# Running maximum of the attention logits taken once per block of four pairs instead of once per pair, across PE, ACT and DVE

A Trainium2 kernel in raw Bass, reviewed for correctness before it was run.

## The reference

~~~python
import numpy as np
import jax
import jax.numpy as jnp
def _softmax(x, axis=-1):
    return jax.nn.softmax(x, axis=axis)
def _gelu(x):
    return jax.nn.gelu(x, approximate=True)
def _silu(x):
    return jax.nn.silu(x)
def _sigmoid(x):
    return jax.nn.sigmoid(x)
def _layernorm(x, axis=-1, eps=1e-05):
    m = jnp.mean(x, axis=axis, keepdims=True)
    v = jnp.var(x, axis=axis, keepdims=True)
    return (x - m) / jnp.sqrt(v + eps)
def _scatter_add(tgt, idx, src, axis=0):
    return tgt.at[idx].add(src)
def _segment_sum(src, seg, n):
    return jax.ops.segment_sum(src, seg, n)
kernel_name = 'mk_gnn_resnorm_d1_gnn_r8_0c3a28'
def setup_inputs(seed: int=0):
    np.random.seed(seed)
    _w = jnp.asarray
    def _rec_inputs():
        import jax
        import jax.numpy as jnp
        _gk = jax.random.key(seed)
        x = -0.000202 + 1 * jax.random.normal(jax.random.fold_in(_gk, 1), (12500, 128), jnp.float32)
        src = jax.random.randint(jax.random.fold_in(_gk, 2), (200000,), 0, 12500, jnp.int32)
        dst = jnp.minimum((12500 * jax.random.uniform(jax.random.fold_in(_gk, 3), (200000,)) ** 2.0).astype(jnp.int32), 99999)
        _o = jnp.argsort(dst, stable=True)
        src = src[_o]
        dst = dst[_o]
        edge_attr_128 = 7.68618e-05 + 1.00005 * jax.random.normal(jax.random.fold_in(_gk, 11), (200000, 128), jnp.float32)
        return (x, src, dst, edge_attr_128)
    x, src, dst, edge_attr_128 = _rec_inputs()
    def _L0_gnn_setup():
        import jax, jax.numpy as jnp
        import numpy as np
        HIDDEN = 128
        HEADS = 8
        HEAD_DIM = HIDDEN // HEADS
        N_NODES = 6250
        N_EDGES = 62500
        key = jax.random.key(seed)
        ks = jax.random.split(key, 12)
        s = 1.0 / np.sqrt(HIDDEN)
        inp = {'edge_state': jax.random.normal(ks[0], (N_NODES, HIDDEN), jnp.float32), 'lg_edge_index': jax.random.randint(ks[1], (2, N_EDGES), 0, N_NODES, jnp.int64), 'angle_emb': jax.random.normal(ks[2], (N_EDGES, HIDDEN), jnp.float32), 'Wq': jax.random.normal(ks[3], (HIDDEN, HIDDEN), jnp.float32) * s, 'bq': jnp.zeros((HIDDEN,), jnp.float32), 'Wk': jax.random.normal(ks[4], (HIDDEN, HIDDEN), jnp.float32) * s, 'bk': jnp.zeros((HIDDEN,), jnp.float32), 'Wv': jax.random.normal(ks[5], (HIDDEN, HIDDEN), jnp.float32) * s, 'bv': jnp.zeros((HIDDEN,), jnp.float32), 'We': jax.random.normal(ks[6], (HIDDEN, HIDDEN), jnp.float32) * s, 'Wskip': jax.random.normal(ks[7], (HIDDEN, HIDDEN), jnp.float32) * s, 'bskip': jnp.zeros((HIDDEN,), jnp.float32), 'Wbeta': jax.random.normal(ks[8], (3 * HIDDEN, 1), jnp.float32) * s, 'ln_gamma': jnp.ones((HIDDEN,), jnp.float32), 'ln_beta': jnp.zeros((HIDDEN,), jnp.float32)}
        return inp
    _L0_gnn_all = _L0_gnn_setup()
    _L0_gnn_in = {k: v for k, v in _L0_gnn_all.items() if k in ('Wq', 'bq', 'Wk', 'bk', 'Wv', 'bv', 'We', 'Wskip', 'bskip', 'Wbeta', 'ln_gamma', 'ln_beta')}
    del _L0_gnn_all
    return {'x': x, 'src': src, 'dst': dst, 'edge_attr_128': edge_attr_128, 'L0_gnn_Wq': _L0_gnn_in['Wq'], 'L0_gnn_bq': _L0_gnn_in['bq'], 'L0_gnn_Wk': _L0_gnn_in['Wk'], 'L0_gnn_bk': _L0_gnn_in['bk'], 'L0_gnn_Wv': _L0_gnn_in['Wv'], 'L0_gnn_bv': _L0_gnn_in['bv'], 'L0_gnn_We': _L0_gnn_in['We'], 'L0_gnn_Wskip': _L0_gnn_in['Wskip'], 'L0_gnn_bskip': _L0_gnn_in['bskip'], 'L0_gnn_Wbeta': _L0_gnn_in['Wbeta'], 'L0_gnn_ln_gamma': _L0_gnn_in['ln_gamma'], 'L0_gnn_ln_beta': _L0_gnn_in['ln_beta']}
def reference(x, src, dst, edge_attr_128, L0_gnn_Wq, L0_gnn_bq, L0_gnn_Wk, L0_gnn_bk, L0_gnn_Wv, L0_gnn_bv, L0_gnn_We, L0_gnn_Wskip, L0_gnn_bskip, L0_gnn_Wbeta, L0_gnn_ln_gamma, L0_gnn_ln_beta):
    import jax
    import jax.numpy as jnp
    def _L0_gnn_ref(edge_state, lg_edge_index, angle_emb, Wq, bq, Wk, bk, Wv, bv, We, Wskip, bskip, Wbeta, ln_gamma, ln_beta):
        import jax, jax.numpy as jnp
        import numpy as np
        HIDDEN = 128
        HEADS = 8
        HEAD_DIM = HIDDEN // HEADS
        N_NODES = 6250
        N_EDGES = 62500
        N = edge_state.shape[0]
        H, D = (HEADS, HEAD_DIM)
        src = lg_edge_index[0]
        dst = lg_edge_index[1]
        q = (edge_state @ Wq + bq).reshape(N, H, D)
        k = (edge_state @ Wk + bk).reshape(N, H, D)
        v = (edge_state @ Wv + bv).reshape(N, H, D)
        e = (angle_emb @ We).reshape(-1, H, D)
        k_e = k[src] + e
        v_e = v[src] + e
        alpha = jnp.einsum('ehd,ehd->eh', q[dst], k_e) / jnp.sqrt(jnp.float32(D))
        m = jax.ops.segment_max(alpha, dst, num_segments=N)
        a = jnp.exp(alpha - m[dst])
        z = jax.ops.segment_sum(a, dst, num_segments=N)
        attn = a / z[dst]
        out = jax.ops.segment_sum(attn[:, :, None] * v_e, dst, num_segments=N)
        out = out.reshape(N, H * D)
        x_r = edge_state @ Wskip + bskip
        beta = jax.nn.sigmoid(jnp.concatenate([out, x_r, out - x_r], axis=-1) @ Wbeta)
        out = beta * x_r + (1.0 - beta) * out
        mu = jnp.mean(out, axis=-1, keepdims=True)
        var = jnp.mean(jnp.square(out - mu), axis=-1, keepdims=True)
        out = (out - mu) / jnp.sqrt(var + 1e-05) * ln_gamma + ln_beta
        return edge_state + jax.nn.relu(out)
    edge_index = jnp.stack([src, dst])
    x = _layernorm(x + _L0_gnn_ref(x, edge_index, edge_attr_128, L0_gnn_Wq, L0_gnn_bq, L0_gnn_Wk, L0_gnn_bk, L0_gnn_Wv, L0_gnn_bv, L0_gnn_We, L0_gnn_Wskip, L0_gnn_bskip, L0_gnn_Wbeta, L0_gnn_ln_gamma, L0_gnn_ln_beta), axis=-1)
    return x
_drawn_inputs = setup_inputs
def setup_inputs(seed=0):
    import zlib
    import numpy as np
    out = dict(_drawn_inputs(seed))
    spreads = {'L0_gnn_bq': (0.0, 0.386),
     'L0_gnn_bk': (0.0, 0.8),
     'L0_gnn_bv': (0.0, 0.1),
     'L0_gnn_bskip': (0.0, 0.1),
     'L0_gnn_ln_gamma': (1.0, 0.2),
     'L0_gnn_ln_beta': (0.0, 0.1)}
    factors = {}
    for name, (base, spread) in spreads.items():
        noise = np.random.default_rng([zlib.crc32(name.encode()), seed]).standard_normal(out[name].shape)
        drawn = base * np.exp(spread * noise) if base else spread * noise
        out[name] = jnp.asarray(drawn.astype(out[name].dtype))
    for name, factor in factors.items():
        out[name] = (out[name] * factor).astype(out[name].dtype)
    return out
~~~

## The kernel before

This version passed the check below.

Parts that the change does not touch are left out, as marked.

~~~python
import math
from contextlib import ExitStack
import concourse.bass as bass
from concourse import mybir
F32 = mybir.dt.float32
BF16 = mybir.dt.bfloat16
I32 = mybir.dt.int32
ALU = mybir.AluOpType
ACT = mybir.ActivationFunctionType
AX_X = mybir.AxisListType.X
RMAX = bass.bass_isa.ReduceOp.max
P = 128
H = 8
D = 16
C = H * D
N_NODES = 12500
N_EDGES = 200000
TILES_G = 4
EDGES_G = TILES_G * P
TILES_Q = 2 * TILES_G
PAIRS = 2 * -(-N_EDGES // (4 * EDGES_G))
GROUPS = 2 * PAIRS
TILES = GROUPS * TILES_G
EDGES = TILES * P
REAL_TILES = -(-N_EDGES // P)
REAL_GROUPS = -(-REAL_TILES // TILES_G)
BLOCKS = 99
ROWS = BLOCKS * P
OUT_BLOCKS = 98
AC = C + H
PAIR = TILES_Q * P
FP = PAIRS // 2
FK = GROUPS // FP
LAG = 4
EARLY_PAIRS = PAIRS - 8
KEPT = 112
EPS = 1e-5
RANGE = 60.0
BIG = 1e30
TB = 3
TSLOTS = 4
TAB_ROUNDS = BLOCKS // TB
Q_ROUNDS = 4
ROUND = 4
KVQ_DMAS = 6
W_DMAS = 6
ZERO_DMAS = 11
ZERO_W = BLOCKS * AC // ZERO_DMAS
UNITS = OUT_BLOCKS // 2
ALL_UNITS = UNITS + 2
UW = 2 * P
CG = C + 1
BIAS_K = 3
STAGES = ("xr", "seen", "gate", "keep", "mix", "inv1", "off1", "unit", "turn", "bend", "lift", "back", "rows", "spread", "inv2",
          "off2", "norm", "out")
DELTAS = (0, 1, 0, 1, 0, 1, 0, 1, 1, 1, 0, 2, 1, 0, 1, 0, 1, 1)
Q_UNITS = -(-ROWS // UW)
Q_AHEAD = 6
STEPS = PAIRS + 22
# ... lines 60 to 87 left out
def build(nc, xT, x, eaT, srcT, dstT, dst, edgeT, w, out):
    ctx = ExitStack()
    with ctx:
        def sb(name, shape, dt=F32):
            return ctx.enter_context(nc.sbuf_tensor(name, shape, dt))
        def ps(name, shape):
            return ctx.enter_context(nc.psum_tensor(name, shape, F32))
        def sem(name):
            return ctx.enter_context(nc.semaphore(name))
        kv_tab = nc.dram_tensor("kv_tab", (ROWS, 2 * C), F32).ap()
        q_tab = nc.dram_tensor("q_tab", (ROWS, C), F32).ap()
        sum_tab = nc.dram_tensor("sum_tab", (ROWS, AC), F32).ap()
        first_tab = nc.dram_tensor("first_tab", (GROUPS, AC), F32).ap()
        max_tab = nc.dram_tensor("max_tab", (ROWS, H), F32).ap()
        rel_row = nc.dram_tensor("rel_row", (1, EDGES), BF16).ap()
# ... lines 103 to 129 left out
        src_all = sb("src_all", [P, TILES], I32)
        dst_all = sb("dst_all", [P, TILES], I32)
        neg_rel = sb("neg_rel", [P, TILES])
        first = sb("first", [1, GROUPS])
        first_b = sb("first_b", [P, GROUPS])
        rel_rows = sb("rel_rows", [PAIRS // 2, 2 * PAIR], BF16)
        bad = sb("bad", [P, 4])
        bad_all = sb("bad_all", [P, 1])
        flag = sb("flag", [P, 1], I32)
        lows = sb("lows", [P, PAIRS])
        spread = sb("spread", [P, 4])
        wide = sb("wide", [P, 1], I32)
        kv = sb("kv", [P, 4, TILES_G, 2 * C])
        kv_spare = sb("kv_spare", [P, 2 * C])
        ea = sb("ea", [P, 2, 2 * EDGES_G])
        row_b = sb("row_b", [P, 2, 2 * EDGES_G], BF16)
        q_win = sb("q_win", [P, 4, C])
        hot_ne = sb("hot_ne", [P, 4, EDGES_G])
        dist_en = sb("dist_en", [P, 2, TILES_G, P], BF16)
# ... lines 149 to 384 left out
        G_OWN, G_EXP, G_WV, G_DVE = 4, 18, 20, 23
        H_DVE, H_ACT, H_PE = 15, 10, 3
        at, ready = plan()
        build = query_plan()
        SPOT_STEP = [t for t, us in at["xr"].items() if UNITS in us][0]
# ... lines 390 to 608 left out
        def _(pool):
# ... lines 610 to 676 left out
            with pool.If(general):
                def tile_rows(t):
                    pool.sem_inc(g_go, 1)
                    pool.tensor_copy(g_idx[:, 0:1], src_all[:, bass.ds(t, 1)]).then_inc(g_idx_ok, 1)
                    pool.tensor_copy(g_idx[:, 1:2], dst_all[:, bass.ds(t, 1)]).then_inc(g_idx_ok, 1)
                    pool.wait_ge(g_idx_ok, 2 * t + 2)
                    pool.sem_inc(g_go, 1)
# ... lines 684 to 708 left out
        def _(pe):
            pe.wait_ge(w_ok, 1)
            def table_step(r):
                pe.wait_ge(xt_ld[r % TSLOTS], 16 * (r // TSLOTS + 1))
                width = 3 * C if r < Q_ROUNDS else 2 * C
                for b in range(TB):
                    if r >= 2:
                        pe.wait_ge(tab_ev, (r - 2) * TB + b + 1)
                    pe.matmul(tab_banks[r % 2 * TB + b][:, 0:width], xt_buf[:, r % TSLOTS, b:TB * P:TB], w_kvq[:, 0:width],
                              start=True, stop=True).then_inc(tab_mm, 1)
            for r in range(5):
                table_step(r)
            pe.wait_ge(cast_ok, 1)
            pe.matmul(max_ps[:, 0:GROUPS], ones_f[:, :], first[:, :], start=True, stop=True).then_inc(first_mm, 1)
            for r in range(5, TAB_ROUNDS):
                table_step(r)
# ... lines 725 to 728 left out
            def biases_made():
                pe.wait_ge(wskip_ok, 2)
                pe.wait_ge(bias_ok, 7)
            def edge_part(q, par, u, i, first_use):
                g = 2 * q + u
                if u == 0:
# ... lines 735 to 741 left out
                mm.then_inc(e_ok, 1)
            def q_spread(q, par, u, i, first_use):
                g = 2 * q + u
                if u == 0:
                    pe.wait_ge(qw_ld[par], 32 * (i + 1))
                pe.wait_ge(hotne_ok, g + 1)
                if not first_use:
                    pe.wait_ge(prod_ok, g - 1)
                for t in range(TILES_G):
                    mm = pe.matmul(q_ps[u][:, t * P:(t + 1) * P], hot_ne[:, 2 * par + u, t * P:(t + 1) * P],
                                   q_win[:, 2 * par + u, :], start=True, stop=True)
                mm.then_inc(q_ok, 1)
            def top_row(q, par, copied=None):
                pe.wait_ge(top_ok, q + 1)
                if copied is not None:
                    pe.wait_ge(negp_ok, q)
                    pe.wait_ge(negm_ok, copied)
                pe.transpose(max_ps[0:1, 0:P], top[:, par:par + 1], ident[:, :]).then_inc(topT_ok, 1)
            def max_spread(q, par, read, copied=None):
                pe.wait_ge(max_ok, q + 2)
                pe.wait_ge(negp_ok, read)
                if copied is not None:
                    pe.wait_ge(negm_ok, copied)
                pe.matmul(neg_ps, ones_f[:, :], neg_max[:, par:par + 1], start=True, stop=True
                          ).then_inc(maxb_ok, 1)
            seen = {"xr": 0, "turn": 0, "back": 0, "query": 0}
            def make_queries(r):
                pe.wait_ge(xq_ld[r % 4], 16 * len(range(r, Q_AHEAD - 1, -4)))
                n = q_blocks(r)
                pe.matmul(xr_to[:, 0:n, 0:C], ones_b[:, :], bias3[:, CG:CG + C].unsqueeze(1).to_broadcast([BIAS_K, n, C]),
                          start=True, stop=False)
                for b in range(n):
                    mm = pe.matmul(xr_to[:, b, 0:C], xq[:, r % 4, b:n * P:n], w_kvq[:, 2 * C:3 * C], start=False,
# ... lines 775 to 777 left out
            def project(u, t):
# ... lines 779 to 781 left out
                else:
                    pe.wait_ge(spot_ev, u - UNITS + 1)
                pe.wait_ge(sums_ok, min(2 * t - 3, GROUPS))
                if u:
                    pe.wait_ge(xr_ev, u)
# ... lines 787 to 792 left out
            def turn_free(t):
                pe.wait_ge(sums_ok, min(2 * t - 2, GROUPS))
                if seen["turn"]:
                    pe.wait_ge(bend_ok, seen["turn"])
# ... lines 797 to 806 left out
            def turn_back(u, t):
# ... lines 808 to 816 left out
                seen["back"] = u + 1
            def node_sums(q, par, u, first_use=False):
                g = 2 * q + u
                s = 2 * par + u
# ... lines 821 to 840 left out
                pe.wait_ge(hoten_ok, g + 1)
                pe.wait_ge(denom_ok, q + 1)
                pe.wait_ge(wv_ok, g + 1)
                if not first_use:
                    pe.wait_ge(sums_ok, g - 1)
                for t in range(TILES_G):
                    mm = pe.matmul(sum_ps[u][:, 0:AC], hot_en[:, s, t, :], wv[:, s, t, :], start=(t == 0),
                                   stop=(t == TILES_G - 1))
                mm.then_inc(sum_ok, 1)
            def step(q, par, i, sums=True, first_use=False, last=False, top=True, spread=True):
                if sums:
                    for u in range(2):
                        node_sums(q - 1, 1 - par, u, first_use)
                if not last:
                    for u in range(2):
                        edge_part(q + 1, 1 - par, u, i + par, False)
                if not last:
                    for u in range(2):
                        q_spread(q + 1, 1 - par, u, i + par, False)
                if spread:
                    max_spread(q - LAG + 1, 1 - par, q - 1, q - LAG + 1)
                if top:
                    top_row(q - 1, 1 - par, min(max(q - LAG + 2, 1), PAIRS - LAG))
            with pe.If(grouped):
                for u in range(2):
                    edge_part(0, 0, u, 0, True)
                for u in range(2):
                    q_spread(0, 0, u, 0, True)
                for u in range(2):
                    edge_part(1, 1, u, 0, False)
                biases_made()
                top_row(0, 0)
                max_spread(0, 0, 1)
                for u in range(2):
                    q_spread(1, 1, u, 0, False)
                step(1, 1, 0, first_use=True, top=False, spread=False)
                step(2, 0, 1, spread=False)
                step(3, 1, 1, spread=False)
                for i in range(1, rounds - 1):
                    for k in range(ROUND):
                        step(ROUND * i + k, k % 2, (ROUND // 2) * i + k // 2)
                for q in range(PAIRS - ROUND, PAIRS):
                    step(q, q % 2, q // 2, last=q == PAIRS - 1, spread=q - LAG + 1 < PAIRS - LAG)
                for u in range(2):
                    node_sums(PAIRS - 1, 1, u)
                top_row(PAIRS - 1, 1, PAIRS - LAG)
                max_spread(PAIRS - 1, 1, PAIRS, PAIRS - LAG)
                def fix_sums():
                    pe.wait_ge(mask_ok, 2 * FK + 2)
                    pe.wait_ge(prod_ok, GROUPS)
                    pe.wait_ge(firsts_ok, 2)
                    for k in range(FK):
                        for m in range(FK):
                            mm = pe.matmul(q_ps[k // 2][0:FP, (k % 2) * AC:(k % 2 + 1) * AC], alike[:, m, k:GROUPS:FK],
                                           firsts[:, m, :], start=(m == 0), stop=(m == FK - 1))
                        mm.then_inc(fix_mm, 1)
# ... lines 897 to 920 left out
            with pe.If(general):
                with pe.Fori(0, TILES) as t:
                    pe.wait_ge(g_ld, 32 * t + 32)
                    pe.matmul(e_ps[0][:, 0:C], g_ea, we[:, :], start=True, stop=True).then_inc(g_pe, 1)
                    pe.wait_ge(g_dve, G_DVE * t + G_OWN)
                    for h in range(H):
# ... lines 927 to 929 left out
                    pe.wait_ge(g_dve, G_DVE * t + G_WV)
                    pe.matmul(sum_ps[0][:, 0:AC], g_same, g_wv, start=True, stop=True).then_inc(g_pe, 1)
                with pe.Fori(0, OUT_BLOCKS) as b:
                    pe.wait_ge(h_ld, 32 * b + 32)
                    pe.matmul(sum_ps[0][:, 0:CG], ones_b[:, :], bias3[:, 0:CG], start=True, stop=False)
                    pe.matmul(sum_ps[0][:, 0:CG], h_xt, wskip[:, :], start=False, stop=True).then_inc(h_pe, 1)
                    pe.wait_ge(h_act, H_ACT * b + 6)
                    pe.transpose(sum_ps[1][:, 0:P], h_mix, ident[:, :]).then_inc(h_pe, 1)
                    pe.wait_ge(h_dve, H_DVE * b + 12)
                    pe.transpose(e_ps[0][:, 0:C], h_bent, ident[:, :]).then_inc(h_pe, 1)
        @block.scalar
        def _(act):
            act.preload_act_table_set("natural_log_exp_and_others")
            act.wait_ge(dst_ld, 32)
            act.copy(first[:, :], dst_all[0:1, 0:TILES:TILES_G]).then_inc(cast_ok, 1)
            act.copy(dst_rows_f, dst_rows).then_inc(cast_ok, 1)
            act.copy(neg_rel[:, :], dst_all[:, :]).then_inc(cast_ok, 1)
            act.wait_ge(first_mm, 1)
            act.copy(first_b[:, :], max_ps[:, 0:GROUPS]).then_inc(cast_ok, 1)
            act.wait_ge(edge_ld, 16)
            act.copy(edge_f[:, :, :], edge_i[:, :, :]).then_inc(cast_ok, 1)
            act.wait_ge(eps_ok, 1)
            act.wait_ge(flag_ok, 1)
            grouped = act.value_load(flag[0:1, 0:1], min_val=0, max_val=1)
            act.wait_ge(iota_ok, 4)
            act.wait_ge(setup, 5)
            def edge_distance(q, u, first_use=False):
                g = 2 * q + u
                if not first_use:
                    act.wait_ge(hoten_ok, g - 1)
                for t in range(TILES_G):
                    last = act.activation(dist_en[:, u, t, :], iota_n[:, :], ACT.Abs,
                                          bias=neg_rel[:, bass.ds(g * TILES_G + t, 1)])
                last.then_inc(disten_ok, 1)
            def edge_one_hot(q, par, u, reuse):
                g = 2 * q + u
                act.wait_ge(disten_ok, g + 1)
                if reuse:
                    act.wait_ge(sum_ok, g - 3)
                act.activation(hot_en[:, 2 * par + u, :, :], dist_en[:, u, :, :], ACT.Relu, bias=1.0, scale=-1.0
                               ).then_inc(hoten_ok, 1)
            def maximum_out(m, cols):
                act.wait_ge(maxb_ok, m + 1)
                act.copy(used_b[:, cols], neg_ps).then_inc(negm_ok, 1)
            def weights(q, par, copies, reuse=True):
                act.wait_ge(negm_ok, copies)
                act.wait_ge(logit_ok, 2 * q + 2)
                if q:
                    act.wait_ge(wv_ok, 2 * q)
                act.wait_ge(hotne_ok, min(2 * q + 4, GROUPS))
                scores = ring[:, q % ROUND, :].rearrange("p (t h) -> p t h", h=H)
                act.activation(wt[:, 2 * par:2 * par + 2, :, :].rearrange("p a t h -> p (a t) h"), scores,
                               ACT.Exp, bias=used_b[:, q:q + 1]).then_inc(exp_ok, 1)
                if reuse:
                    act.wait_ge(sum_ok, 2 * q - 2)
                act.activation(wv[:, 2 * par:2 * par + 2, :, C:AC].rearrange("p a t h -> p (a t) h"), scores,
                               ACT.Exp, bias=used_b[:, q:q + 1]).then_inc(denom_ok, 1)
            def sums_out(q, par, u, i=None):
                g = 2 * q + u
                act.wait_ge(sum_ok, g + 1)
                if i is not None:
                    act.wait_ge(sums_st, 16 * (g - 3))
                    act.wait_ge(rows_st[par], 16 * i)
                act.copy(sums[:, 2 * par + u, :], sum_ps[u][:, 0:AC]).then_inc(sums_ok, 1)
            def see(u):
                m = height(u)
                act.wait_ge(xr_mm, u + 1)
                if u >= 3:
                    act.wait_ge(mix_ok, u - 2)
                act.copy(u_xr[0:m, u % 3, :, :], xr_to[0:m, :, :]).then_inc(xr_ev, 1)
            def queries_out(r):
                act.wait_ge(qrow_mm, r - Q_AHEAD + 1)
                if r >= Q_AHEAD + 4:
                    act.wait_ge(qrow_st[r % 4], 16 * len(range(r - 4, Q_AHEAD - 1, -4)))
                n = q_blocks(r)
                act.copy(q_made[:, r % 4, 0:n, :], xr_to[:, 0:n, 0:C]).then_inc(qrow_ev, 1)
            def bend(u):
                m = height(u)
# ... lines 1008 to 1012 left out
            def fetch_rows(u):
                m = height(u)
                act.wait_ge(back_mm, u + 1)
                if u >= 4:
                    act.wait_ge(rows_out[u % 4], 16 * (u // 4))
                act.copy(u_row[0:m, u % 4, :, :], back_to(u)[0:m, :, :]).then_inc(row_ev, 1)
            def gate_exp(u):
                m = height(u)
                act.wait_ge(xr_ev, u + 1)
                act.wait_ge(score_ok, u + 1)
                for k in range(2):
                    last = act.activation(u_gate[0:m, 1, u % 8, k:k + 1], u_gate[0:m, 0, u % 8, k:k + 1], ACT.Exp,
                                          scale=-1.0, bias=u_xr[0:m, u % 3, k, C:CG])
                last.then_inc(gexp_ok, 1)
            def keep(u):
                m = height(u)
                act.wait_ge(gate_ready, u + 1)
                for k in range(2):
                    last = act.mul(unit_sums(u)[0:m, k, 0:C], unit_sums(u)[0:m, k, 0:C], u_gate[0:m, 4, u % 8, k:k + 1])
                last.then_inc(keep_ok, 1)
            def inverse(u, which):
                m = height(u)
# ... lines 1035 to 1039 left out
                act.activation(u_inv[0:m, which, u % 8, :], u_log[0:m, which, u % 8, :], ACT.Exp, scale=-0.5
                               ).then_inc(inv_ok[which], 1)
            def normal(u, which, rows, done):
                m = height(u)
                act.wait_ge(off_ok[which], u + 1)
                for k in range(2):
                    last = act.activation(rows[0:m, k, :], rows[0:m, k, :], ACT.Identity,
                                          bias=u_off[0:m, which, u % 8, k:k + 1], scale=u_inv[0:m, which, u % 8, k:k + 1])
                last.then_inc(done, 1)
            def banks_out(t):
                for u in due("seen", t):
# ... lines 1051 to 1070 left out
            def spot_out_of_bank():
                act.wait_ge(spot_mm, 1)
                for v in range(2):
                    u = UNITS + v
                    act.wait_ge(back_mm, u - 7)
                    act.copy(u_xt[:, u % 8, :, 0:FP], spot_to[:, 2 * v:2 * v + 2, :]).then_inc(spot_ev, 1)
            def step(q, par, i, first=None):
                stores = first is None or first >= 2
                if stores:
                    for u in range(2):
                        sums_out(q - 2, par, u, i - 1 if first is None else None)
                banks_out(q)
                if first is None and q > LAG:
                    maximum_out(q - LAG, slice(q, q + 1))
                edge_distance(q, 0, first == 0)
                edge_one_hot(q, par, 0, first is None or first >= 2)
                edge_distance(q, 1, first == 0)
                unit_part(q)
                if first == 0:
                    act.wait_ge(maxb_ok, 1)
                    act.copy(used_b[:, 0:LAG + 1], neg_ps.to_broadcast([P, LAG + 1])).then_inc(negm_ok, 1)
                weights(q, par, q - LAG + 1 if first is None else 1, first is None or first >= 2)
                edge_one_hot(q, par, 1, first is None or first >= 2)
            with act.If(grouped):
                for q in range(ROUND):
                    step(q, q % 2, 0, q)
                for i in range(1, rounds - 1):
                    for k in range(ROUND):
                        step(ROUND * i + k, k % 2, (ROUND // 2) * i + k // 2)
                for q in range(PAIRS - ROUND, PAIRS):
                    step(q, q % 2, q // 2)
                def end_scales():
                    act.wait_ge(maxb_ok, PAIRS - LAG + 1)
                    act.copy(neg_end[:, :], neg_ps).then_inc(end_ok, 1)
                    act.wait_ge(end_ok, 1)
                    act.wait_ge(negs_ok, 3)
                    act.activation(scales[:, :], negs[:, :], ACT.Exp, scale=-1.0, bias=neg_end[0:FP, :]
                                   ).then_inc(scales_ok, 1)
                for t in range(PAIRS, STEPS):
                    if t < PAIRS + 2:
                        for u in range(2):
                            sums_out(t - 2, t % 2, u, (t - 2) // 2)
# ... lines 1113 to 1123 left out
            with act.If(general):
# ... lines 1125 to 1127 left out
                with act.Fori(0, OUT_BLOCKS) as b:
                    act.wait_ge(h_pe, H_PE * b + 1)
                    act.copy(h_xr, sum_ps[0][:, 0:CG]).then_inc(h_act, 1)
                    act.wait_ge(h_act, H_ACT * b + 1)
                    act.wait_ge(h_dve, H_DVE * b + 4)
# ... lines 1133 to 1153 left out
        def _(dve):
            dve.memset(ones_f[:, :], 1.0)
            dve.memset(neg_max[:, :], BIG).then_inc(max_ok, 1)
            dve.wait_ge(iota_ok, 2)
            dve.tensor_scalar(ident[:, :], iota_pn[:, :], 0.0, None, ALU.is_equal).then_inc(ident_ok, 1)
            dve.wait_ge(kvq_ld, 16 * KVQ_DMAS)
            dve.tensor_scalar(w_kvq[:, 2 * C:3 * C], w_kvq[:, 2 * C:3 * C], D ** -0.5, None, ALU.mult).then_inc(w_ok, 1)
# ... lines 1161 to 1205 left out
            dve.wait_ge(gap_ok, 4)
            dve.tensor_reduce(bad[0:FP, 2:3], gaps[:, :, :].rearrange("p a k -> p (a k)"), AX_X, ALU.max).then_inc(low_ok, 1)
            dve.wait_ge(gap_ok, 5)
            dve.scalar_tensor_tensor(put_i[:, :], again[:, :], float(ROWS), edge_f[:, 0, :], ALU.mult, ALU.add
                                     ).then_inc(put_ok, 1)
            dve.tensor_reduce(bad[:, 1:2], neg_rel[:, :], AX_X, ALU.min, negate=True).then_inc(low_ok, 1)
            for r in range(19, 21):
                table_rows(r)
            dve.wait_ge(low_ok, 3)
            dve.tensor_scalar(bad[:, 1:2], bad[:, 1:2], float(-KEPT), None, ALU.add).then_inc(setup, 1)
            dve.wait_ge(setup, 4)
            dve.tensor_reduce(bad[:, 3:4], bad[:, 0:3], AX_X, ALU.max).then_inc(setup, 1)
            dve.memset(eps_b[:, :], EPS).then_inc(eps_ok, 1)
            for r in range(21, 29):
# ... lines 1220 to 1245 left out
            dve.tensor_tensor(bias_part[:, 2, :], bias_left[:, :], bias_part[:, 1, :], ALU.subtract)
            dve.tensor_scalar(bias3[:, :], bias_part[:, 0, :], ident[0:BIAS_K, 0:1], None, ALU.mult).then_inc(bias_ok, 1)
            for k in range(1, BIAS_K):
                dve.wait_ge(bias_ok, 4 + k)
# ... lines 1250 to 1252 left out
            grouped = dve.value_load(flag[0:1, 0:1], min_val=0, max_val=1)
            def keys_values(q, par, u, i, reuse):
                g = 2 * q + u
                s = 2 * par + u
# ... lines 1257 to 1264 left out
                if u == 0:
                    dve.tensor_tensor(kve[:, s, 0, :, :], head_rows(q).rearrange("p (a c) -> p a c", a=2),
                                      e4[:, 0, :, :].to_broadcast([P, 2, C]), ALU.add).then_inc(kve_ok, 1)
                a = 1 - u
                if u == 0:
                    dve.wait_ge(kv_ld[s], 16 * ((TILES_G - 1) * i + real_tiles(g) - 1))
                dve.tensor_tensor(kve[:, s, a:TILES_G, :, :],
                                  kv[:, s, a:TILES_G, :].rearrange("p t (a c) -> p t a c", a=2),
                                  e4[:, a:TILES_G, :, :].to_broadcast([P, TILES_G - a, 2, C]), ALU.add).then_inc(kve_ok, 1)
            def products(q, par, u, first_use):
                g = 2 * q + u
                s = 2 * par + u
                dve.wait_ge(q_ok, g + 1)
                dve.wait_ge(kve_ok, kve_count(g))
                if not (first_use and par == 0):
                    dve.wait_ge(logit_ok, g - 1)
                dve.tensor_tensor(prod[:, u, :].rearrange("p (t c) -> p t c", c=C),
                                  q_ps[u][:, :].rearrange("p (t c) -> p t c", c=C),
                                  kve[:, s, :, 0, :], ALU.mult).then_inc(prod_ok, 1)
            def logits(q):
                dve.wait_ge(prod_ok, 2 * q + 2)
                if q >= ROUND:
                    dve.wait_ge(denom_ok, q - ROUND + 1)
                dve.tensor_reduce(ring[:, q % ROUND, :], prod[:, :, :].rearrange("p u (h d) -> p (u h) d", d=D), AX_X,
                                  ALU.add).then_inc(logit_ok, 2)
            def pair_top(q, par, reuse=True):
                dve.wait_ge(logit_ok, 2 * q + 2)
                if reuse:
                    dve.wait_ge(topT_ok, q - 1)
                dve.tensor_reduce(top[:, par:par + 1], ring[:, q % ROUND, :], AX_X,
                                  ALU.max).then_inc(top_ok, 1)
                dve.tensor_reduce(lows[:, bass.ds(q, 1)], ring[:, q % ROUND, :], AX_X,
                                  ALU.min, negate=True).then_inc(lows_ok, 1)
            def pair_max(q, par, spread):
                dve.wait_ge(topT_ok, q + 1)
                dve.wait_ge(max_ok, q + 1)
                dve.tensor_reduce(neg_pair[:, :], max_ps[0:1, 0:P], AX_X, ALU.max, negate=True).then_inc(negp_ok, 1)
                dve.wait_ge(negp_ok, q + 1)
                if spread is not None:
                    dve.wait_ge(maxb_ok, spread)
                dve.tensor_tensor(neg_max[:, par:par + 1], neg_max[:, 1 - par:2 - par], neg_pair[:, :],
                                  ALU.min).then_inc(max_ok, 1)
            def weighted(q, par, reuse):
                s = 2 * par
                dve.wait_ge(exp_ok, q + 1)
                if reuse:
                    dve.wait_ge(sum_ok, 2 * q - 2)
                dve.tensor_tensor(wv[:, s:s + 2, :, 0:C].rearrange("p s t (h d) -> p (s t) h d", d=D),
                                  kve[:, s:s + 2, :, 1, :].rearrange("p s t (h d) -> p (s t) h d", d=D),
                                  wt[:, s:s + 2, :, :].rearrange("p s t h -> p (s t) h").unsqueeze(3).to_broadcast(
                                      [P, TILES_Q, H, D]), ALU.mult).then_inc(wv_ok, 2)
            def node_one_hot(q, par, i, reuse=True):
                dve.wait_ge(row_ld[par], 16 * (i + 1))
                if reuse:
                    dve.wait_ge(q_ok, 2 * q - 2)
                dve.tensor_tensor(hot_ne[:, 2 * par:2 * par + 2, :].rearrange("p u e -> p (u e)"), row_b[:, par, :],
                                  row_id.to_broadcast([P, PAIR]), ALU.is_equal).then_inc(hotne_ok, 2)
            def attention(u):
                m = height(u)
# ... lines 1324 to 1326 left out
                else:
                    dve.wait_ge(fix_ok, 2 * (u - UNITS) + 2)
                dve.tensor_scalar(u_rz[0:m, u % 8, :, :], rows[0:m, :, C:AC], 1e-30, None, ALU.max).then_inc(den_ok, 1)
                dve.wait_ge(den_ok, u + 1)
                dve.reciprocal(u_rz[0:m, u % 8, :, :], u_rz[0:m, u % 8, :, :]).then_inc(rz_ok, 1)
# ... lines 1332 to 1338 left out
                for k in range(2):
                    last = dve.tensor_tensor_reduce(u_junk[0:m, k, :], rows[0:m, k, 0:C], w_out[0:m, :], 1.0, 0.0, ALU.mult,
                                                    ALU.add, u_gate[0:m, 0, u % 8, k:k + 1])
                last.then_inc(score_ok, 1)
            def gate(u):
                m = height(u)
# ... lines 1345 to 1351 left out
            def statistics(u, which, rows):
                m = height(u)
                s = 2 * (u % 8)
                for k in range(2):
                    last = dve.bn_stats(u_bn[0:m, which, s + k, :], rows[0:m, k, :])
                last.then_inc(bn_ok[which], 1)
                dve.wait_ge(bn_ok[which], u + 1)
                for k in range(2):
                    last = dve.bn_aggr(u_mv[0:m, which, s + k, :], u_bn[0:m, which, s + k, :])
                last.then_inc(mv_ok[which], 1)
            def offset(u, which):
                m = height(u)
# ... lines 1364 to 1367 left out
            def mix(u):
# ... lines 1369 to 1372 left out
                for k in range(2):
                    last = dve.scalar_tensor_tensor(u_mix[0:m, u % 3, k, :], u_xr[0:m, u % 3, k, 0:C],
                                                    u_gate[0:m, 3, u % 8, k:k + 1], unit_sums(u)[0:m, k, 0:C],
                                                    ALU.mult, ALU.add)
                last.then_inc(mix_ok, 1)
                dve.wait_ge(mix_ok, u + 1)
                statistics(u, 0, u_mix[:, u % 3, :, :])
# ... lines 1380 to 1400 left out
                for u in due("mix", t):
                    mix(u)
            def step(q, par, i, first=None, ahead=True):
                reuse = first is None or first >= 2
                for u in range(2):
                    keys_values(q, par, u, i, reuse)
                for u in range(2):
                    products(q, par, u, first == 0)
                logits(q)
                pair_top(q, par, reuse)
                if first is None or first >= 3:
                    pair_max(q - 2, par, q - 3 if first is None else None)
                if first == 0:
                    pair_max(0, 0, None)
                weighted(q, par, reuse)
                if ahead:
                    node_one_hot(q + 2, par, i + 1)
                unit_part(q)
            with dve.If(grouped):
                dve.tensor_copy(row_id, part_id[:, :]).then_inc(rowid_ok, 1)
                dve.wait_ge(rowid_ok, 1)
                for q in range(2):
                    node_one_hot(q, q, 0, False)
# ... lines 1424 to 1428 left out
                    dve.tensor_scalar(lower[:, k, :], first_b[0:FP, :], edge_f[:, 0, k:k + 1], BIG, ALU.is_ge,
                                      ALU.mult).then_inc(mask_ok, 1)
                for c in range(2):
                    dve.tensor_scalar(own[:, c, :], pair_id[:, :], float(c), None, ALU.is_equal).then_inc(mask_ok, 1)
                for i in range(1, rounds - 1):
                    for k in range(ROUND):
                        step(ROUND * i + k, k % 2, (ROUND // 2) * i + k // 2)
                def lower_by_pair(a, b):
                    dve.wait_ge(mask_ok, 2 * FK + 2)
                    dve.wait_ge(negm_ok, b - LAG)
                    by_pair = lower[:, :, 2 * a:2 * b].rearrange("p k (j u) -> p k j u", u=2)
                    dve.tensor_tensor(by_pair, by_pair, used_b[0:FP, a:b].unsqueeze(1).unsqueeze(3).to_broadcast(
                        [FP, FK, b - a, 2]), ALU.add).then_inc(mask_ok, 1)
                for q in range(PAIRS - ROUND, PAIRS):
                    step(q, q % 2, q // 2, ahead=q + 2 < PAIRS)
                    if q == PAIRS - 3:
                        lower_by_pair(0, EARLY_PAIRS)
                    if q == PAIRS - 2:
                        dve.wait_ge(mask_ok, 2 * FK + 3)
                        dve.tensor_reduce(early_min[:, 0, :], lower[:, :, 0:2 * EARLY_PAIRS], AX_X, ALU.min
                                          ).then_inc(mask_ok, 1)
                pair_max(PAIRS - 2, 0, PAIRS - LAG)
                pair_max(PAIRS - 1, 1, PAIRS - LAG)
                def own_scales():
                    lower_by_pair(EARLY_PAIRS, PAIRS)
                    for c in range(2):
                        dve.tensor_tensor_reduce(own_junk[:, c, :], own[:, c, :], used_b[0:FP, :], 1.0, 0.0, ALU.mult,
                                                 ALU.add, negs[:, c:c + 1]).then_inc(negs_ok, 1)
                    dve.wait_ge(mask_ok, 2 * FK + 5)
                    dve.wait_ge(lows_ok, PAIRS)
                    dve.tensor_reduce(spread[:, 1:2], lows[:, :], AX_X, ALU.max).then_inc(wide_steps, 1)
                    dve.tensor_reduce(early_min[:, 1, :], lower[:, :, 2 * EARLY_PAIRS:GROUPS], AX_X, ALU.min
                                      ).then_inc(mask_ok, 1)
                    dve.wait_ge(mask_ok, 2 * FK + 6)
                    dve.tensor_tensor(negs[:, 2:2 + FK], early_min[:, 0, :], early_min[:, 1, :], ALU.min
                                      ).then_inc(negs_ok, 1)
                def scale_firsts():
                    dve.wait_ge(scales_ok, 1)
                    dve.wait_ge(firsts_ld, 16)
# ... lines 1468 to 1470 left out
                    dve.wait_ge(end_ok, 1)
                    dve.tensor_scalar(spread[:, 0:1], neg_end[:, :], -1.0, None, ALU.mult).then_inc(wide_steps, 1)
                def fix_base(v):
                    dve.wait_ge(base_ld, 16 * FK)
# ... lines 1475 to 1489 left out
            with dve.Else():
                dve.memset(spread[:, 0:2], BIG).then_inc(wide_steps, 2)
            dve.wait_ge(spread_ok, 1)
            dve.tensor_tensor(spread[:, 0:1], spread[:, 2:3], spread[:, 3:4], ALU.add).then_inc(wide_steps, 1)
            dve.wait_ge(wide_steps, 3)
            dve.tensor_scalar(wide[:, :], spread[:, 0:1], RANGE, 0.0, ALU.is_le, ALU.is_equal).then_inc(wide_ok, 1)
            dve.wait_ge(wide_ok, 1)
            general = dve.value_load(wide[0:1, 0:1], min_val=0, max_val=1)
            def general_tile(t):
                done = [0]
                def link(ins):
                    done[0] += 1
                    ins.then_inc(g_dve, 1)
                    dve.wait_ge(g_dve, G_DVE * t + done[0])
                dve.wait_ge(g_ld, 32 * t + 32)
                for k in range(4):
# ... lines 1506 to 1578 left out
_WEIGHTS = ("Wq", "bq", "Wk", "bk", "Wv", "bv", "We", "Wskip", "bskip", "Wbeta", "ln_gamma", "ln_beta")
def kernel(**inputs):
# ... lines 1581 to 1607 left out
    aps = {n: nc.dram_tensor(n, a.shape, mybir.dt.from_np(a.dtype), kind="ExternalInput").ap()
           for n, a in arrays.items()}
    out = nc.dram_tensor("out", (OUT_BLOCKS * P, C), F32, kind="ExternalOutput").ap()
# ... lines 1611 to 1615 left out
~~~

## The change

The kernel scales its exponentials by a running maximum that lags behind the logits, and the old code updated it for every pair. This version reduces the whole four-pair `ring` at once, so the top reduction, transpose, minimum update, spread matmul and copy into `used_b` each run about once per `BLOCK` of four pairs. Pair 0 alone seeds the first `LEAD` = 8 columns, and each later copy fills four columns of `used_b`. The waits on `top_ok`, `topT_ok`, `negp_ok`, `max_ok`, `maxb_ok`, `negm_ok` and `lows_ok` are renumbered from pairs to blocks.

~~~diff
--- before.py
+++ after.py
@@ -30,9 +30,11 @@
 AC = C + H
 PAIR = TILES_Q * P
 FP = PAIRS // 2
 FK = GROUPS // FP
-LAG = 4
+BLOCK = 4
+LEAD = 2 * BLOCK
+TOPS = PAIRS // BLOCK + 1
 EARLY_PAIRS = PAIRS - 8
 KEPT = 112
 EPS = 1e-5
 RANGE = 60.0
@@ -135,9 +137,9 @@
         rel_rows = sb("rel_rows", [PAIRS // 2, 2 * PAIR], BF16)
         bad = sb("bad", [P, 4])
         bad_all = sb("bad_all", [P, 1])
         flag = sb("flag", [P, 1], I32)
-        lows = sb("lows", [P, PAIRS])
+        lows = sb("lows", [P, TOPS - 1])
         spread = sb("spread", [P, 4])
         wide = sb("wide", [P, 1], I32)
         kv = sb("kv", [P, 4, TILES_G, 2 * C])
         kv_spare = sb("kv_spare", [P, 2 * C])
@@ -750,20 +752,18 @@
                 for t in range(TILES_G):
                     mm = pe.matmul(q_ps[u][:, t * P:(t + 1) * P], hot_ne[:, 2 * par + u, t * P:(t + 1) * P],
                                    q_win[:, 2 * par + u, :], start=True, stop=True)
                 mm.then_inc(q_ok, 1)
-            def top_row(q, par, copied=None):
-                pe.wait_ge(top_ok, q + 1)
-                if copied is not None:
-                    pe.wait_ge(negp_ok, q)
-                    pe.wait_ge(negm_ok, copied)
-                pe.transpose(max_ps[0:1, 0:P], top[:, par:par + 1], ident[:, :]).then_inc(topT_ok, 1)
-            def max_spread(q, par, read, copied=None):
-                pe.wait_ge(max_ok, q + 2)
-                pe.wait_ge(negp_ok, read)
-                if copied is not None:
-                    pe.wait_ge(negm_ok, copied)
-                pe.matmul(neg_ps, ones_f[:, :], neg_max[:, par:par + 1], start=True, stop=True
+            def top_row(m):
+                pe.wait_ge(top_ok, m + 1)
+                if m:
+                    pe.wait_ge(negp_ok, m)
+                    pe.wait_ge(negm_ok, min(m, TOPS - 2))
+                pe.transpose(max_ps[0:1, 0:P], top[:, m % 2:m % 2 + 1], ident[:, :]).then_inc(topT_ok, 1)
+            def max_spread(m):
+                pe.wait_ge(max_ok, m + 2)
+                pe.wait_ge(negp_ok, m + 1)
+                pe.matmul(neg_ps, ones_f[:, :], neg_max[:, m % 2:m % 2 + 1], start=True, stop=True
                           ).then_inc(maxb_ok, 1)
             seen = {"xr": 0, "turn": 0, "back": 0, "query": 0}
             def make_queries(r):
                 pe.wait_ge(xq_ld[r % 4], 16 * len(range(r, Q_AHEAD - 1, -4)))
@@ -846,9 +846,9 @@
                 for t in range(TILES_G):
                     mm = pe.matmul(sum_ps[u][:, 0:AC], hot_en[:, s, t, :], wv[:, s, t, :], start=(t == 0),
                                    stop=(t == TILES_G - 1))
                 mm.then_inc(sum_ok, 1)
-            def step(q, par, i, sums=True, first_use=False, last=False, top=True, spread=True):
+            def step(q, par, i, sums=True, first_use=False, last=False):
                 if sums:
                     for u in range(2):
                         node_sums(q - 1, 1 - par, u, first_use)
                 if not last:
@@ -856,36 +856,36 @@
                         edge_part(q + 1, 1 - par, u, i + par, False)
                 if not last:
                     for u in range(2):
                         q_spread(q + 1, 1 - par, u, i + par, False)
-                if spread:
-                    max_spread(q - LAG + 1, 1 - par, q - 1, q - LAG + 1)
-                if top:
-                    top_row(q - 1, 1 - par, min(max(q - LAG + 2, 1), PAIRS - LAG))
+                if q % BLOCK == 2 and BLOCK < q <= PAIRS - BLOCK:
+                    max_spread(q // BLOCK)
+                if q % BLOCK == 0:
+                    top_row(q // BLOCK)
             with pe.If(grouped):
                 for u in range(2):
                     edge_part(0, 0, u, 0, True)
                 for u in range(2):
                     q_spread(0, 0, u, 0, True)
                 for u in range(2):
                     edge_part(1, 1, u, 0, False)
                 biases_made()
-                top_row(0, 0)
-                max_spread(0, 0, 1)
+                top_row(0)
+                max_spread(0)
                 for u in range(2):
                     q_spread(1, 1, u, 0, False)
-                step(1, 1, 0, first_use=True, top=False, spread=False)
-                step(2, 0, 1, spread=False)
-                step(3, 1, 1, spread=False)
+                step(1, 1, 0, first_use=True)
+                step(2, 0, 1)
+                step(3, 1, 1)
                 for i in range(1, rounds - 1):
                     for k in range(ROUND):
                         step(ROUND * i + k, k % 2, (ROUND // 2) * i + k // 2)
                 for q in range(PAIRS - ROUND, PAIRS):
-                    step(q, q % 2, q // 2, last=q == PAIRS - 1, spread=q - LAG + 1 < PAIRS - LAG)
+                    step(q, q % 2, q // 2, last=q == PAIRS - 1)
                 for u in range(2):
                     node_sums(PAIRS - 1, 1, u)
-                top_row(PAIRS - 1, 1, PAIRS - LAG)
-                max_spread(PAIRS - 1, 1, PAIRS, PAIRS - LAG)
+                top_row(TOPS - 1)
+                max_spread(TOPS - 1)
                 def fix_sums():
                     pe.wait_ge(mask_ok, 2 * FK + 2)
                     pe.wait_ge(prod_ok, GROUPS)
                     pe.wait_ge(firsts_ok, 2)
@@ -969,9 +969,9 @@
                 act.activation(hot_en[:, 2 * par + u, :, :], dist_en[:, u, :, :], ACT.Relu, bias=1.0, scale=-1.0
                                ).then_inc(hoten_ok, 1)
             def maximum_out(m, cols):
                 act.wait_ge(maxb_ok, m + 1)
-                act.copy(used_b[:, cols], neg_ps).then_inc(negm_ok, 1)
+                act.copy(used_b[:, cols], neg_ps.to_broadcast([P, BLOCK])).then_inc(negm_ok, 1)
             def weights(q, par, copies, reuse=True):
                 act.wait_ge(negm_ok, copies)
                 act.wait_ge(logit_ok, 2 * q + 2)
                 if q:
@@ -1079,18 +1079,18 @@
                 if stores:
                     for u in range(2):
                         sums_out(q - 2, par, u, i - 1 if first is None else None)
                 banks_out(q)
-                if first is None and q > LAG:
-                    maximum_out(q - LAG, slice(q, q + 1))
+                if q % BLOCK == BLOCK - 1 and BLOCK < q < PAIRS - BLOCK:
+                    maximum_out(q // BLOCK, slice(q + 1, q + 1 + BLOCK))
                 edge_distance(q, 0, first == 0)
                 edge_one_hot(q, par, 0, first is None or first >= 2)
                 edge_distance(q, 1, first == 0)
                 unit_part(q)
                 if first == 0:
                     act.wait_ge(maxb_ok, 1)
-                    act.copy(used_b[:, 0:LAG + 1], neg_ps.to_broadcast([P, LAG + 1])).then_inc(negm_ok, 1)
-                weights(q, par, q - LAG + 1 if first is None else 1, first is None or first >= 2)
+                    act.copy(used_b[:, 0:LEAD], neg_ps.to_broadcast([P, LEAD])).then_inc(negm_ok, 1)
+                weights(q, par, max(1, q // BLOCK), first is None or first >= 2)
                 edge_one_hot(q, par, 1, first is None or first >= 2)
             with act.If(grouped):
                 for q in range(ROUND):
                     step(q, q % 2, 0, q)
@@ -1099,9 +1099,9 @@
                         step(ROUND * i + k, k % 2, (ROUND // 2) * i + k // 2)
                 for q in range(PAIRS - ROUND, PAIRS):
                     step(q, q % 2, q // 2)
                 def end_scales():
-                    act.wait_ge(maxb_ok, PAIRS - LAG + 1)
+                    act.wait_ge(maxb_ok, TOPS - 1)
                     act.copy(neg_end[:, :], neg_ps).then_inc(end_ok, 1)
                     act.wait_ge(end_ok, 1)
                     act.wait_ge(negs_ok, 3)
                     act.activation(scales[:, :], negs[:, :], ACT.Exp, scale=-1.0, bias=neg_end[0:FP, :]
@@ -1286,24 +1286,23 @@
                 if q >= ROUND:
                     dve.wait_ge(denom_ok, q - ROUND + 1)
                 dve.tensor_reduce(ring[:, q % ROUND, :], prod[:, :, :].rearrange("p u (h d) -> p (u h) d", d=D), AX_X,
                                   ALU.add).then_inc(logit_ok, 2)
-            def pair_top(q, par, reuse=True):
-                dve.wait_ge(logit_ok, 2 * q + 2)
-                if reuse:
-                    dve.wait_ge(topT_ok, q - 1)
-                dve.tensor_reduce(top[:, par:par + 1], ring[:, q % ROUND, :], AX_X,
-                                  ALU.max).then_inc(top_ok, 1)
-                dve.tensor_reduce(lows[:, bass.ds(q, 1)], ring[:, q % ROUND, :], AX_X,
-                                  ALU.min, negate=True).then_inc(lows_ok, 1)
-            def pair_max(q, par, spread):
-                dve.wait_ge(topT_ok, q + 1)
-                dve.wait_ge(max_ok, q + 1)
+            def top_out(m, scores, done):
+                dve.wait_ge(logit_ok, done)
+                if m >= 2:
+                    dve.wait_ge(topT_ok, m - 1)
+                dve.tensor_reduce(top[:, m % 2:m % 2 + 1], scores, AX_X, ALU.max).then_inc(top_ok, 1)
+                if m:
+                    dve.tensor_reduce(lows[:, m - 1:m], scores, AX_X, ALU.min, negate=True).then_inc(lows_ok, 1)
+            def running_max(m, spread):
+                dve.wait_ge(topT_ok, m + 1)
+                dve.wait_ge(max_ok, m + 1)
                 dve.tensor_reduce(neg_pair[:, :], max_ps[0:1, 0:P], AX_X, ALU.max, negate=True).then_inc(negp_ok, 1)
-                dve.wait_ge(negp_ok, q + 1)
-                if spread is not None:
+                dve.wait_ge(negp_ok, m + 1)
+                if spread:
                     dve.wait_ge(maxb_ok, spread)
-                dve.tensor_tensor(neg_max[:, par:par + 1], neg_max[:, 1 - par:2 - par], neg_pair[:, :],
+                dve.tensor_tensor(neg_max[:, m % 2:m % 2 + 1], neg_max[:, 1 - m % 2:2 - m % 2], neg_pair[:, :],
                                   ALU.min).then_inc(max_ok, 1)
             def weighted(q, par, reuse):
                 s = 2 * par
                 dve.wait_ge(exp_ok, q + 1)
@@ -1406,13 +1405,15 @@
                     keys_values(q, par, u, i, reuse)
                 for u in range(2):
                     products(q, par, u, first == 0)
                 logits(q)
-                pair_top(q, par, reuse)
-                if first is None or first >= 3:
-                    pair_max(q - 2, par, q - 3 if first is None else None)
-                if first == 0:
-                    pair_max(0, 0, None)
+                if q == 0:
+                    top_out(0, ring[:, 0, :], 2)
+                    running_max(0, 0)
+                if q % BLOCK == BLOCK - 1:
+                    top_out(q // BLOCK + 1, ring[:, :, :].rearrange("p r c -> p (r c)"), 2 * q + 2)
+                if q % BLOCK == 1 and q > BLOCK:
+                    running_max(q // BLOCK, q // BLOCK - 1)
                 weighted(q, par, reuse)
                 if ahead:
                     node_one_hot(q + 2, par, i + 1)
                 unit_part(q)
@@ -1434,9 +1435,9 @@
                     for k in range(ROUND):
                         step(ROUND * i + k, k % 2, (ROUND // 2) * i + k // 2)
                 def lower_by_pair(a, b):
                     dve.wait_ge(mask_ok, 2 * FK + 2)
-                    dve.wait_ge(negm_ok, b - LAG)
+                    dve.wait_ge(negm_ok, b // BLOCK - 1)
                     by_pair = lower[:, :, 2 * a:2 * b].rearrange("p k (j u) -> p k j u", u=2)
                     dve.tensor_tensor(by_pair, by_pair, used_b[0:FP, a:b].unsqueeze(1).unsqueeze(3).to_broadcast(
                         [FP, FK, b - a, 2]), ALU.add).then_inc(mask_ok, 1)
                 for q in range(PAIRS - ROUND, PAIRS):
@@ -1446,17 +1447,17 @@
                     if q == PAIRS - 2:
                         dve.wait_ge(mask_ok, 2 * FK + 3)
                         dve.tensor_reduce(early_min[:, 0, :], lower[:, :, 0:2 * EARLY_PAIRS], AX_X, ALU.min
                                           ).then_inc(mask_ok, 1)
-                pair_max(PAIRS - 2, 0, PAIRS - LAG)
-                pair_max(PAIRS - 1, 1, PAIRS - LAG)
+                running_max(TOPS - 2, TOPS - 3)
+                running_max(TOPS - 1, TOPS - 2)
                 def own_scales():
                     lower_by_pair(EARLY_PAIRS, PAIRS)
                     for c in range(2):
                         dve.tensor_tensor_reduce(own_junk[:, c, :], own[:, c, :], used_b[0:FP, :], 1.0, 0.0, ALU.mult,
                                                  ALU.add, negs[:, c:c + 1]).then_inc(negs_ok, 1)
                     dve.wait_ge(mask_ok, 2 * FK + 5)
-                    dve.wait_ge(lows_ok, PAIRS)
+                    dve.wait_ge(lows_ok, TOPS - 1)
                     dve.tensor_reduce(spread[:, 1:2], lows[:, :], AX_X, ALU.max).then_inc(wide_steps, 1)
                     dve.tensor_reduce(early_min[:, 1, :], lower[:, :, 2 * EARLY_PAIRS:GROUPS], AX_X, ALU.min
                                       ).then_inc(mask_ok, 1)
                     dve.wait_ge(mask_ok, 2 * FK + 6)
~~~

## The check

The check is the build for the chip, then a run in the instruction-level simulator with its race detector on. The run must end, and the outputs must be finite and agree with the reference within bounds. The ways it can end:

A. it passes
B. a data race: two accesses to the same memory (SBUF, PSUM or DRAM) that nothing orders, a PSUM bank conflict among them
C. a semaphore race: a wait that different increments can meet, or an increment or clear that is not ordered with a wait and can change what the wait sees
D. deadlock or hang: instructions wait on each other for ever, whether the build finds the cycle, the simulator stops, or the run times out
E. NaN or inf turns up in an output or on the way
F. wrong values: finite, but they differ from the reference by more than the check allows
G. a read of memory that was never written or still holds another tile's data, or an access out of bounds
H. the build refuses the kernel: no space, an operand or instruction that the hardware rules do not allow, or a check of the builder such as low-precision accumulation
I. the chip stops the program with an error

## The review, before the run

The numbers are `PAIRS` = 2·98 = 196, `GROUPS` = 392, `BLOCK` = 4, `TOPS` = 50 and `EARLY_PAIRS` = 188. Update m = 0 covers pair 0. Update m ≥ 1 covers block m−1, so m runs from 0 to 49.

**Counts per producer**
- `top_out` runs for m = 0 at q = 0 and for m = q//4+1 at q = 3, 7, …, 195. That is 50 calls, each once. `lows` gets columns 0..48, matching `[P, TOPS - 1]` and `wait_ge(lows_ok, TOPS - 1)`.
- `top_row` runs for m = 0, then q = 4..192 gives m = 1..48, then `top_row(TOPS - 1)`. That is 50 calls.
- `max_spread` runs for m = 0, then q = 6..190 gives m = 1..47, then m = 49. That is 49 calls, matching `act.wait_ge(maxb_ok, TOPS - 1)`.
- `negm_ok` gets one increment from the first copy and 47 from q = 7..191, so 48. This matches `min(m, TOPS - 2)`.
- `running_max` runs for m = 0. The condition `if q % BLOCK == 1 and q > BLOCK` then gives q = 5, 9, …, 193, so m = 1..48. The tail adds `running_max(TOPS - 2, TOPS - 3)` and `running_max(TOPS - 1, TOPS - 2)`, which are m = 48 and m = 49.

Update 48 therefore runs twice. The step loop has no upper bound on q, and `for q in range(PAIRS - ROUND, PAIRS)` covers 193. That is 51 calls where the waits assume 50.

**What the extra call does**
- After step 193, `negp_ok` = 49 and `max_ok` = 50. `top_row(49)` on PE needs `top_ok` ≥ 50, `negp_ok` ≥ 49 and `negm_ok` ≥ 48. All can be met once `top_out(49)` in step 195 is done.
- It reads `max_ps[0:1, 0:P]` after `unit_part(195)`.
- PE passes `node_sums(195)` once `weighted(195)` is done and then transposes into the same `max_ps[0:1, 0:P]`. No wait orders that write against the second read, in either direction. The PSUM page of the Trainium skill says a TensorE write meeting a VectorE read in one bank and quadrant is a collision that the hardware does not arbitrate.
- The second call raises `negp_ok` to 50 and `max_ok` to 51. In `running_max(49)`, `wait_ge(negp_ok, m + 1)` asks for 50 and passes before its own reduce has finished. The following `tensor_tensor` then reads `neg_pair` with no wait on its writer. The VectorE page of the Trainium skill says program order does not make such a read safe.
- `max_spread(49)` waits for `max_ok` ≥ 51 and `negp_ok` ≥ 50. The second call meets both, so PE may read `neg_max[:, 1:2]` while `running_max(49)` writes it.

Repeating the minimum is idempotent, so the values may survive. The accesses are still unordered.

**Checked and found safe**
- `max_ps` and `neg_ps` in the steady loop: `top_row(m)` waits for copy m−1 and read m−1, and `max_spread(m)` waits for read m.
- `neg_max` reuse in the steady loop: update m waits `maxb_ok` ≥ m−1, which covers the spread of m−2.
- `top` reuse: `topT_ok` ≥ m−1 covers the transpose of m−2.
- `used_b`: columns 0..7 come from the first copy, and copy m fills 4m+4..4m+7, up to 195. `max(1, q // BLOCK)` names the right copy. `b // BLOCK - 1` gives 46 for 188 and 48 for 196, both correct.
- `ring`: the block reduce waits for `2 * q + 2`. The next `logits` write comes after later DVE work that it waits for.
- Progress: `top_out(m)` at q = 4m−1, `top_row(m)` at 4m, `running_max(m)` at 4m+1, `max_spread(m)` at 4m+2 and the copy at 4m+3 go forward without a cycle. The waits of the extra call are already met and its increments only raise counts, so it cannot block.
- Semaphores: each changed one is raised by a single engine in order, so this is a miscount and not competing increments.
- Numerics: an older maximum is still bounded by the `RANGE` test on the final maximum and `lows`.
- Shapes: `to_broadcast([P, BLOCK])` follows the form the old first copy used.

The place that deserves least trust is the tail call `running_max(TOPS - 2, TOPS - 3)` together with the unbounded step condition.

Chances: A 4%, B 88%, C 3%, D 2%, E 0.5%, F 1.5%, G 0.5%, H 0.3%, I 0.2%.

Forecast: B

## The result

The version failed with a data race.

~~~text
PsumBankConflict: PSUM bank conflict (core 0): DVE READ(max_ps) and the earlier PE WRITE(max_ps) both use PSUM bank 6, partitions 0-31, and nothing orders them: the earlier instruction is PE instruction #5341 and engine DVE is only synchronized with PE instructions through #5317. Two engines may not access one 2048-byte PSUM bank within the same 32-partition quadrant at the same time, reads included and whether or not their bytes overlap (here partitions 0-0 on PE and 0-0 on DVE): the bank is one single-ported RAM per partition and the hardware does not arbitrate. On trn2 the NEFF runs to completion and NRT reports TRAINIUM_NC_ERROR_TYPE_PSUM_COLLISION (NRT_EXEC_COMPLETED_WITH_ERR, code 1004), a colliding read can return corrupted data and a colliding Activation or DVE write is mostly dropped; measured for every pairing of a PE write, an Activation read or write and a DVE read or write in one block, clean across quadrants and across banks. Order the two with a semaphore wait, or put them on different banks. (neuron-cc's scheduler fences such pairs, in a pass concourse does not run; Tile serializes the accesses to each PSUM bank.)
Prior Instruction I-31117 :  PE Matmult wait:S[negm_ok]>=48 out=[dt.float32@max_ps_set:[[512, 1], [1, 128]]] in=[dt.float32@ident_set:[[128, 128], [1, 128]], dt.float32@top_set+1:[[2, 128], [1, 1]]] start_tensor_calc=True stop_tensor_calc=True is_transpose=True tile_size=(128, 32) tile_position=(0, 0)  update:S[topT_ok]++1
Current Instruction I-47386 : DVE TensorReduce wait:S[max_ok]>=49 out=[dt.float32@neg_pair_set:[[1, 1], [1, 1]]] in=[dt.float32@max_ps_set:[[512, 1], [1, 128]]] op=AluOpType.max axis=AxisListType.X negate=True  update:S[negp_ok]++1
~~~

## The repair

A later version passed the same check. Against the failing version:

~~~diff
--- before.py
+++ after.py
@@ -1442,19 +1442,18 @@
                         [FP, FK, b - a, 2]), ALU.add).then_inc(mask_ok, 1)
                 for q in range(PAIRS - ROUND, PAIRS):
                     step(q, q % 2, q // 2, ahead=q + 2 < PAIRS)
                     if q == PAIRS - 3:
                         lower_by_pair(0, EARLY_PAIRS)
                     if q == PAIRS - 2:
                         dve.wait_ge(mask_ok, 2 * FK + 3)
                         dve.tensor_reduce(early_min[:, 0, :], lower[:, :, 0:2 * EARLY_PAIRS], AX_X, ALU.min
                                           ).then_inc(mask_ok, 1)
-                running_max(TOPS - 2, TOPS - 3)
                 running_max(TOPS - 1, TOPS - 2)
                 def own_scales():
                     lower_by_pair(EARLY_PAIRS, PAIRS)
                     for c in range(2):
                         dve.tensor_tensor_reduce(own_junk[:, c, :], own[:, c, :], used_b[0:FP, :], 1.0, 0.0, ALU.mult,
                                                  ALU.add, negs[:, c:c + 1]).then_inc(negs_ok, 1)
                     dve.wait_ge(mask_ok, 2 * FK + 5)
                     dve.wait_ge(lows_ok, TOPS - 1)
                     dve.tensor_reduce(spread[:, 1:2], lows[:, :], AX_X, ALU.max).then_inc(wide_steps, 1)
~~~

## Why

**The fault.** The DVE performs running-maximum update 48 twice.

`PAIRS` is 196, `BLOCK` is 4 and `TOPS` is 50, so updates 0 to 49 are planned. In `step`, the lines `if q % BLOCK == 1 and q > BLOCK:` and `running_max(q // BLOCK, q // BLOCK - 1)` have no upper bound on q. The last loop, `for q in range(PAIRS - ROUND, PAIRS)`, covers q = 192 to 195, so q = 193 performs update 48. The tail then calls `running_max(TOPS - 2, TOPS - 3)`, which is update 48 again.

In the earlier kernel, both tail calls were needed. A step there made the update of pair `q - 2`, so q = 195 reached pair 193 and left 194 and 195 over. In block units, only update 49 is left over.

**The order of events.**
- The prior instruction in the message reads `top_set+1` and waits for `negm_ok` ≥ 48. `top_row(48)` has the same wait value but reads column 0, so this is `top_row(49)`.
- The current instruction waits for `max_ok` ≥ 49, which is `wait_ge(max_ok, m + 1)` with m = 48. It is the second call, because `top_row(49)` waits for `negp_ok` ≥ 49, and the first call supplies that count.
- After step 193, `negp_ok` is 49 and `max_ok` is 50. `top_out(49)` in step 195 supplies `top_ok` = 50. After that, `node_sums(PAIRS - 1, 1, u)` still holds the PE until `weighted` of step 195 is done, but no printed wait holds `top_row(49)` back until the second call.
- The second call asks for `topT_ok` ≥ 49 and `max_ok` ≥ 49. Earlier transposes and updates met both, and neither count includes the transpose of `top_row(49)`.

So the PE writes `max_ps[0:1, 0:P]` and the DVE reads the same row, in bank 6 and quadrant 0, with no wait between them. That is the reported conflict.

**What else the extra call does.** It would raise `negp_ok` to 50 and `max_ok` to 51 one update early. The waits on those two counts in `running_max(49)` and `max_spread(49)` would then no longer cover the accesses they guard. The run stopped before any such report, so this comes from the code and was not run.

There is also a value at stake. If the transpose of row 49 lands first, the repeated call stores the minimum of update 47 and row 49 in `neg_max[:, 0:1]`. That drops row 48, and update 49 builds on the loss.

**The repair.** It deletes one line, `running_max(TOPS - 2, TOPS - 3)`, and nothing else.
- The remaining call `running_max(TOPS - 1, TOPS - 2)` waits for `topT_ok` ≥ 50, so it reads `max_ps` after the transpose.
- `negp_ok` ends at 50. With the initial memset, `max_ok` ends at 51, so each count again belongs to the update it is meant to guard.
- Update 48 is still made, in step 193.

This cures the fault, because the surplus access and the surplus counts are gone. The repaired version passed the same check.

**Not settled.** The evidence does not show which PE instruction is #5317. It also does not show whether the failing version's output would have stayed within bounds. The dropped row changes the final maximum only if the pairs of row 48 hold it.

## On a chip

Yes, it could do harm. The Trainium skill's PSUM page reports that a TensorE write and a VectorE read overlapping in one bank and quadrant raise a collision error, status 1004, and that colliding reads mostly return wrong data. If the transpose merely lands first without overlapping, the code itself shows that a block's maximum can be dropped with no error; whether the two overlap in time on a chip was not run.

## The review in hindsight

The forecast was right. The step that decided it was listing the m values of `running_max` from the loop condition and then adding the tail calls. That gave "51 calls where the waits assume 50", and the review then checked that `topT_ok` ≥ 49 does not cover `top_row(49)`. The message names exactly that pair of accesses.

There is one real flaw: "Repeating the minimum is idempotent, so the values may survive." That holds only if `max_ps` still contains row 48. In the order the tool reports, the PE write comes first, so the repeated call would take row 49. Since `neg_max[:, m % 2:m % 2 + 1]` is rebuilt from the other column, which holds update 47, row 48 would be lost. The review had already found that the two were unordered "in either direction", so the case was in its reach.

## What to carry to other kernels

When a change alters how often a pipelined step runs, list the indices covered by the loop and by the tail calls together, and check that each occurs exactly once. A surplus call need not block: where its waits are already met, as here, they order nothing new, and its increments can let later waits pass early. For a repeated update of a ping-pong accumulator, also ask what its source buffer holds the second time before calling it harmless.
